# A change to a kernel

A Trainium2 kernel in raw Bass. Each change is traced through the code before it is run; then its result is given, and at the end why.

## The inputs

From the reference program:

~~~python
kernel_name = 'mk_recurrent_d2_jaxref_r4_f5de78'
~~~

The reference program's inputs, by name, type and shape:

~~~text
L0_attn_x: float32 [8, 512, 256]
L0_attn_w_qkv: float32 [768, 256]
L0_attn_w_swiglu: float32 [512, 256]
L0_attn_w_out: float32 [256, 256]
L0_ffn_router_w1: float32 [256, 128]
L0_ffn_router_w2: float32 [128, 16]
L0_ffn_w1: float32 [16, 256, 512]
L0_ffn_w2: float32 [16, 256, 512]
L0_ffn_w3: float32 [16, 512, 256]
L1_attn_ln_scale: float32 [256]
L1_attn_ln_bias: float32 [256]
L1_attn_wq: float32 [256, 256]
L1_attn_wk: float32 [256, 256]
L1_attn_wv: float32 [256, 256]
L1_ffn_Wr: float32 [256, 8]
L1_ffn_rb: float32 [8]
L1_ffn_W1: float32 [8, 256, 512]
L1_ffn_W2: float32 [8, 512, 256]
L1_ffn_W3: float32 [8, 256, 512]
L1_ffn_Ws1: float32 [256, 512]
L1_ffn_Ws2: float32 [512, 256]
L1_ffn_Ws3: float32 [256, 512]
~~~

## The kernel

This version passes the check below. Parts that the changes do not touch are left out, as marked.

~~~python
import numpy as np
import concourse.bass as bass
from concourse import mybir
from contextlib import ExitStack
F32 = mybir.dt.float32
F32R = mybir.dt.float32r
I32 = mybir.dt.int32
U32 = mybir.dt.uint32
ALU = mybir.AluOpType
ACT = mybir.ActivationFunctionType
AX = mybir.AxisListType
P = 128
NB, S, D = 8, 512, 256
NTOK = NB * S
T = S // P
# ... lines 16 to 23 left out
NH, HD = 16, 16
QH = 4
NQ = NH // QH
ROW = D + 2
LN_EPS, LN1_EPS, RMS_EPS, CUM_EPS = 1e-5, 1e-6, 1.1920929e-07, 1e-6
def at(ap, i):
    names = "abcdef"[: len(ap.shape) - 1]
    inner = " ".join(names[1:])
    return ap[bass.ds(i, 1)].rearrange(f"o {names[0]} {inner} -> (o {names[0]}) {inner}")
# ... lines 33 to 38 left out
class Steps:
    def __init__(self, eng, sem, per_turn, turn):
        self.eng, self.sem, self.per_turn, self.base, self.n = eng, sem, per_turn, turn * per_turn, 0
# ... lines 42 to 44 left out
    def wait(self, back=0):
# ... lines 46 to 51 left out
    def sb(self, name, shape, dt=F32):
        return self.ctx.enter_context(self.nc.sbuf_tensor(self.tag + name, list(shape), dt))
    def banks(self, n):
        return [self.ctx.enter_context(self.nc.psum_tensor(f"{self.tag}bank{i}", [P, 512], F32)) for i in range(n)]
    def sem(self, name):
        return self.ctx.enter_context(self.nc.semaphore(self.tag + name))
def product3(nc, out, a, b, pairs, first=True, last=True):
# ... lines 59 to 70 left out
def layer0_mixer(nc, R, k, x_b, xn_b, s0_b, f_b, xs_g, none_rows, wqkv_d, wsw_d, wout_d, rw1_d, rw2_d):
    sb, sem = R.sb, R.sem
# ... lines 73 to 79 left out
    scale, r2 = sb("scale", [P, T, 2]), sb("r2", [P, T])
# ... lines 81 to 84 left out
    B = R.banks(8)
# ... lines 86 to 99 left out
    with nc.Block() as block:
# ... lines 101 to 111 left out
            def turn(n, c):
                if n is not None:
                    sp.wait_ge(xn_done, n)
                    sp.dma_start(x[:], at(x_b, n)).then_inc(x_in, 16)
                if c is None:
                    load_weights()
                if c is not None:
                    sp.wait_ge(xn_out, (c + 1) * 16)
                    sp.wait_ge(s0_done, c)
                    sp.dma_start(xres[:], at(xn_b, c)).then_inc(xres_in, 16)
                    zero(c)
                if n is not None:
                    sp.wait_ge(xn_done, n + 1)
                    sp.dma_start(at(xn_b, n), xn[:]).then_inc(xn_out, 16)
                if c is not None:
                    sp.wait_ge(s0_done, c + 1)
                    sp.dma_start(at(s0_b, c), s0[:]).then_inc(s0_out, 16)
# ... lines 129 to 133 left out
        def _(pe):
            def turn(n, c):
# ... lines 136 to 143 left out
                if c is not None:
                    for t in range(T):
# ... lines 146 to 155 left out
                        if t:
                            before = wkv[:, 0, :] if t == 1 else sums[:, t - 2, :]
# ... lines 158 to 210 left out
        def _(act):
            def turn(n, c):
# ... lines 213 to 237 left out
                if n is not None:
# ... lines 239 to 244 left out
                    for t in range(T):
                        nc.scalar.activation(eq[:, t, :], qkv[:, t, 0:D], ACT.Exp, scale=scale[:, t, 0:1]).then_inc(eq_done, 1)
            turns(act, turn)
        @block.gpsimd
        def _(pool):
            nc.gpsimd.memset(half[:], -0.5).then_inc(half_set, 1)
            pool.wait_ge(half_set, 1)
            def turn(n, c):
# ... lines 253 to 268 left out
                own.wait()
                own.step(nc.gpsimd.tensor_tensor(s[1][:, 0:T], s[0][:, 0:T], mv[:, :, 1], ALU.mult))
                own.wait()
                land(pool, k)
                own.step(nc.gpsimd.tensor_scalar(s[2][:, 0:T], s[1][:, 0:T], RMS_EPS, None, ALU.add))
                own.wait()
                pool.wait_ge(kv_done, T * n)
                own.step(nc.gpsimd.tensor_tensor(r2[:], s[2][:, 0:T], half[:, 0:T], ALU.pow))
                own.wait()
# ... lines 278 to 282 left out
                own.wait()
# ... lines 284 to 286 left out
                own.wait()
                land(pool, k)
                own.step(nc.gpsimd.tensor_scalar(s[6], s[5], RMS_EPS, None, ALU.add))
                own.wait()
                own.step(nc.gpsimd.tensor_tensor(s[7], s[6], half[:], ALU.pow))
                own.wait()
# ... lines 293 to 295 left out
                nc.gpsimd.tensor_tensor(scale[:, :, 1], z[:, :, 1], r2[:], ALU.mult).then_inc(scale_done, 1)
# ... lines 297 to 299 left out
        def _(dve):
            def turn(n, c):
                if n is not None:
# ... lines 303 to 306 left out
                    own.wait()
# ... lines 308 to 316 left out
                if c is not None:
                    own = Steps(dve, dve2, 3 * T, c)
                    for t in range(T):
# ... lines 320 to 323 left out
                        own.wait()
                        own.step(nc.vector.scalar_tensor_tensor(den[:, t % 2, :], bank[:, 0:D], CUM_EPS, tmp[:, t % 2, :], ALU.add, ALU.add))
                        own.wait()
                        own.step(nc.vector.reciprocal(rec[:, t % 2, :], den[:, t % 2, :]))
                        own.wait()
# ... lines 329 to 363 left out
def choose_tokens(nc, R, k):
    sb, sem = R.sb, R.sem
    BE = NB * E0
    assert BE == P and 2 * CAP == P
    prob, prob2, ex = sb("prob", [P, S]), sb("prob2", [P, S]), sb("ex", [P, S])
    neg_max, total, inv = sb("neg_max", [P, 1]), sb("total", [P, 1]), sb("inv", [P, 1])
    best, place = sb("best", [P, CAP]), sb("place", [P, CAP], U32)
    row0, row0f = sb("row0", [P, 1], I32), sb("row0f", [P, 1])
    rows, share = sb("rows", [P, 2, CAP]), sb("share", [P, 2, CAP])
    wsum, wsum2, winv = sb("wsum", [P, 1]), sb("wsum2", [P, 1]), sb("winv", [P, 1])
    B = R.banks(3)
    row0_done, lgT, exp_done, listed, listedT, own_sem, placed, nm = [sem(n) for n in ("row0_done", "lgT", "exp_done", "listed", "listedT", "dve", "placed", "nm")]
    with nc.Block() as block:
# ... lines 377 to 380 left out
        def _(pe):
# ... lines 382 to 386 left out
            nc.tensor.transpose(B[2][:, 0:P], share[:].rearrange("p a c -> p (a c)"), k.ident[:]).then_inc(listedT, 1)
        @block.scalar
        def _(act):
            act.wait_ge(nm, 1)
            nc.scalar.activation(ex[:], B[0][:], ACT.Exp, bias=neg_max[:], accum_out=total[:]).then_inc(exp_done, 1)
        @block.vector
        def _(dve):
# ... lines 394 to 396 left out
            own.wait()
            own.step(nc.vector.tensor_copy(row0f[:], row0[:]))
            dve.wait_ge(lgT, 1)
            nc.vector.tensor_reduce(neg_max[:], B[0][:], AX.X, ALU.max, negate=True).then_inc(nm, 1)
            dve.wait_ge(exp_done, 1)
            own.step(nc.vector.reciprocal(inv[:], total[:]))
            own.wait()
            own.step(nc.vector.tensor_scalar(prob[:], ex[:], inv[:], None, ALU.mult))
            own.wait()
            src, dst = prob, prob2
            for r in range(CAP // 8):
                eight = best[:, 8 * r:8 * r + 8]
                own.step(nc.vector.max(eight, src[:]))
                own.wait()
                own.step(nc.vector.max_index(place[:, 8 * r:8 * r + 8], eight, src[:]))
                own.step(nc.vector.match_replace(dst[:], eight, src[:], -1.0))
                own.wait()
                src, dst = dst, src
            own.step(nc.vector.tensor_reduce(wsum[:], best[:], AX.X, ALU.add))
            own.wait()
            own.step(nc.vector.tensor_scalar(wsum2[:], wsum[:], 1e-9, None, ALU.add))
            own.wait()
            own.step(nc.vector.reciprocal(winv[:], wsum2[:]))
            own.wait()
# ... lines 421 to 423 left out
            nc.vector.tensor_scalar(rows[:, 1, :], place[:], row0f[:], None, ALU.add).then_inc(listed, 1)
# ... lines 425 to 432 left out
def layer0_experts(nc, R, k, xn_rows, f_rows, w1_d, w2_d, w3_d):
    sb, sem = R.sb, R.sem
# ... lines 435 to 442 left out
    B = R.banks(8)
# ... lines 444 to 447 left out
        sem(n) for n in ("xT_ps", "x_hi", "x_lo", "w_hi", "w_lo", "up_ps", "sg_done", "h_done", "h_hi", "h_lo", "y_ps", "y_done")]
# ... lines 449 to 454 left out
    with nc.Block() as block:
        @block.sync
        def _(sp):
            def load(e):
                for buf, src in zip(raw, (w1_d, w2_d, w3_d)):
                    sp.dma_start(buf[:], at(src, e)).then_inc(w_in, 16)
# ... lines 461 to 472 left out
            def turn(e, j, u, last):
                if not last:
                    pool.wait_ge(xT_ps, e + 1)
                    fetch(e + 1)
                pool.wait_ge(f_out, 16 * ST * e)
                land(pool, k)
                nc.gpsimd.tensor_copy(slot_b[:], col(k.slot_row, e)).then_inc(slot_b_set, 1)
                pool.wait_ge(slot_b_set, e + 1)
                pool.wait_ge(y_done, e + 1)
                land(pool, k)
                for t in range(ST):
                    nc.gpsimd.indirect_dma_start(f_rows, bass.IndirectOffsetOnAxis(slot_b[:, t:t + 1], 0), y[:, t, :], None,
                                                 compute_op=ALU.add).then_inc(f_out, 16)
# ... lines 486 to 497 left out
            def turn(e, j, u, last):
                pe.wait_ge(w_lo, 3 * (e + 1))
                pe.wait_ge(x_lo, e + 1)
                for f in range(FC):
                    gate, value = B[2 + 2 * (f % 2)], B[3 + 2 * (f % 2)]
                    pe.wait_ge(h_done, FC * e + max(f - 1, 0))
                    for bank, w in ((gate, w1), (value, w2)):
                        ins = product3(nc, bank[:, 0:S], w[u], xT, [((slice(None), c, slice(f * P, (f + 1) * P)), (slice(None), c)) for c in range(DC)])
                    ins.then_inc(up_ps, 1)
                if not last:
                    transpose_x(e + 1)
                pe.wait_ge(y_done, e)
                for t in range(ST):
                    for f in range(FC):
                        if t == 0:
                            pe.wait_ge(h_lo, FC * e + f + 1)
                        ins = product3(nc, B[6 + t // 2][:, (t % 2) * D:(t % 2 + 1) * D], hT, w3[u],
                                       [((slice(None), f, slice(t * P, (t + 1) * P)), (slice(None), f))], f == 0, f == FC - 1)
                    if t % 2 or t == ST - 1:
                        ins.then_inc(y_ps, 1)
# ... lines 518 to 520 left out
        def _(act):
            def high_w(e, u):
                act.wait_ge(w_in, 3 * 16 * (e + 1))
                for src, w in zip(raw, (w1, w2, w3)):
                    nc.scalar.activation(w[u][0][:], src[:], ACT.Copy).then_inc(w_hi, 1)
            def high_x(e):
                act.wait_ge(xT_ps, e + 1)
                act.wait_ge(up_ps, FC * e)
                for c in range(DC):
                    nc.scalar.activation(xT[0][:, c, :], B[c][:, 0:S], ACT.Copy).then_inc(x_hi, 1)
            def high_h(e, f):
# ... lines 532 to 534 left out
                nc.scalar.activation(hT[0][:, f, :], h[:, f % 2, :], ACT.Copy).then_inc(h_hi, 1)
            def turn(e, j, u, last):
                for f in range(FC):
                    act.wait_ge(up_ps, FC * e + f + 1)
                    nc.scalar.activation(sg[:, f % 2, :], B[2 + 2 * (f % 2)][:, 0:S], ACT.Silu).then_inc(sg_done, 1)
                    if f:
                        high_h(e, f - 1)
                high_h(e, FC - 1)
                if not last:
                    high_x(e + 1)
                    high_w(e + 1, 1 - u)
# ... lines 546 to 549 left out
        def _(dve):
            def low_w(e, u):
                for i, (src, w) in enumerate(zip(raw, (w1, w2, w3))):
                    dve.wait_ge(w_hi, 3 * e + i + 1)
                    nc.vector.tensor_tensor(w[u][1][:], src[:], w[u][0][:].bitcast(F32), ALU.subtract).then_inc(w_lo, 1)
# ... lines 555 to 559 left out
            def low_h(e, f):
                dve.wait_ge(h_hi, FC * e + f + 1)
                nc.vector.tensor_tensor(hT[1][:, f, :], h[:, f % 2, :], hT[0][:, f, :].bitcast(F32), ALU.subtract).then_inc(h_lo, 1)
            def turn(e, j, u, last):
                for f in range(FC):
                    dve.wait_ge(sg_done, FC * e + f + 1)
                    if f >= 2:
                        dve.wait_ge(h_lo, FC * e + f - 1)
                    nc.vector.tensor_tensor(h[:, f % 2, :], B[3 + 2 * (f % 2)][:, 0:S], sg[:, f % 2, :], ALU.mult).then_inc(h_done, 1)
                    if f:
                        low_h(e, f - 1)
                low_h(e, FC - 1)
                if not last:
                    low_x(e + 1)
                    low_w(e + 1, 1 - u)
                dve.wait_ge(f_out, 16 * ST * e)
                for t in range(ST):
                    if t % 2 == 0:
                        dve.wait_ge(y_ps, YP * e + t // 2 + 1)
                    ins = nc.vector.tensor_scalar(y[:, t, :], B[6 + t // 2][:, (t % 2) * D:(t % 2 + 1) * D],
                                                  col(k.slot_share, e)[:, t:t + 1], None, ALU.mult)
                ins.then_inc(y_done, 1)
# ... lines 582 to 584 left out
def layer1_prepare(nc, R, k, x_b, s0_b, f0_b, xn_b, v_b, fs_b, qk_d, w):
    sb, sem = R.sb, R.sem
# ... lines 587 to 597 left out
    B = R.banks(8)
# ... lines 599 to 603 left out
        sem(n) for n in ("g_done", "sg0_done", "x1_done", "veps_done", "rstd_done", "ra_done", "xn_done", "xa_done", "xas_done", "xall_done", "tr_ps", "tr_sb",
                         "lg_ps", "lg_sb", "v_set", "v_ps", "v_sb", "qk_ps", "hi_done", "lo_done", "up_ps", "sg_done", "h_done", "y_ps",
                         "y_sb", "dve1", "pool1", "half_set")]
# ... lines 607 to 613 left out
    with nc.Block() as block:
        @block.sync
        def _(sp):
            loads = [(wq, w["wq"]), (wk, w["wk"]), (wv, w["wv"]), (wr, w["Wr"]), (ws1, w["Ws1"]), (ws3, w["Ws3"]), (ws2, w["Ws2"]),
                     (lnw, w["lnw"]), (lnb, w["lnb"]), (lnw_row, w["lnw_row"]), (lnb_row, w["lnb_row"])]
            def load_x(n):
                for buf, src in ((x, x_b), (s0, s0_b), (f0, f0_b)):
                    sp.dma_start(buf[:], at(src, n)).then_inc(x_in, 16)
# ... lines 622 to 626 left out
            def turn(n, c):
                if c is not None:
                    for i in range(2 * DC):
                        u = i % 2
                        sp.wait_ge(hi_done, 2 * DC * c + i + 1)
                        sp.dma_start(at(qk_d[i], c), hi[:, u, :].bitcast(F32)).then_inc(part_out[u], 16)
                        sp.wait_ge(lo_done, 2 * DC * c + i + 1)
                        sp.dma_start(at(qk_d[2 * DC + i], c), lo[:, u, :].bitcast(F32)).then_inc(part_out[u], 16)
                    sp.wait_ge(v_sb, T * (c + 1))
                    sp.dma_start(at(v_b, c), v[:].rearrange("p t h d -> p t (h d)")).then_inc(v_out, 16)
                if n is not None:
                    sp.wait_ge(xn_done, n + 1)
                    sp.dma_start(at(xn_b, n), xn[:]).then_inc(xn_out, 16)
                    if not (isinstance(n, int) and n == LAST):
                        load_x(n + 1)
                if c is not None:
                    sp.wait_ge(y_sb, 2 * (c + 1))
                    sp.dma_start(at(fs_b, c), fs[:]).then_inc(fs_out, 16)
# ... lines 645 to 649 left out
            sp.wait_ge(xn_out, 16 * NB)
            sp.wait_ge(v_out, 16 * NB)
            sp.wait_ge(fs_out, 16 * NB)
            for u in range(2):
                sp.wait_ge(part_out[u], 4 * 16 * NB)
# ... lines 655 to 712 left out
        def _(act):
            def turn(n, c):
                if c is not None:
                    for i in range(2 * DC):
                        act.wait_ge(qk_ps, 2 * DC * c + i + 1)
                        act.wait_ge(part_out[i % 2], 2 * 16 * (DC * c + i // 2))
                        nc.scalar.activation(hi[:, i % 2, :], B[2 + i][:], ACT.Copy).then_inc(hi_done, 1)
# ... lines 720 to 742 left out
        def _(pool):
            nc.gpsimd.memset(v[:, :, :, HD:2 * HD], 0.0).then_inc(v_set, 1)
            nc.gpsimd.memset(half[:], -0.5).then_inc(half_set, 1)
            pool.wait_ge(v_set, 1)
            nc.gpsimd.memset(v[:, :, :, HD:HD + 1], 1.0).then_inc(v_set, 1)
            pool.wait_ge(half_set, 1)
            def turn(n, c):
# ... lines 750 to 757 left out
                own.wait()
                own.step(nc.gpsimd.tensor_tensor(small[:, 1, :], small[:, 0, :], mv[:, :, 1], ALU.mult))
                own.wait()
                land(pool, k)
                own.step(nc.gpsimd.tensor_scalar(small[:, 2, :], small[:, 1, :], LN1_EPS, None, ALU.add))
                own.wait()
# ... lines 764 to 777 left out
        def _(dve):
            def turn(n, c):
                if c is not None:
                    dve.wait_ge(lg_ps, c + 1)
                    nc.vector.tensor_copy(k.logits1[:, bass.ds(c, 1)].rearrange("p o t e -> p (o t e)"), B[6][:, 0:T * E1]).then_inc(lg_sb, 1)
                    for i in range(2 * DC):
                        dve.wait_ge(hi_done, 2 * DC * c + i + 1)
                        nc.vector.tensor_tensor(lo[:, i % 2, :], B[2 + i][:], hi[:, i % 2, :].bitcast(F32), ALU.subtract).then_inc(lo_done, 1)
                    dve.wait_ge(v_out, 16 * c)
                    for t in range(T):
                        dve.wait_ge(v_ps, T * c + t + 1)
                        nc.vector.tensor_copy(v[:, t, :, 0:HD], B[7 - t % 2][:, 0:D].rearrange("p (h d) -> p h d", d=HD)).then_inc(v_sb, 1)
                if n is not None:
# ... lines 791 to 799 left out
                    own.wait()
# ... lines 801 to 810 left out
                if n is not None:
# ... lines 812 to 814 left out
                    for t in range(T):
                        ins = nc.vector.tensor_scalar(xn[:, t, :], x1[:, t, :], mv[:, t, 0:1], rstd[:, t:t + 1], ALU.subtract, ALU.mult)
# ... lines 817 to 826 left out
                    for i in range(2):
                        dve.wait_ge(y_ps, 2 * c + i + 1)
                        if i == 0:
                            dve.wait_ge(fs_out, 16 * c)
                        nc.vector.tensor_copy(flat(fs[:, 2 * i:2 * i + 2, :]), B[6 + i][:]).then_inc(y_sb, 1)
            dve.wait_ge(v_set, 2)
# ... lines 833 to 913 stand in the diff
                nc.gpsimd.tensor_copy(rows[:].bitcast(I32)[:, :, D], k.token[:].rearrange("p (b t) -> p b t", t=T)[:, bass.ds(b, 1)].rearrange("p o t -> p (o t)")).then_inc(slots_set, 1)
                for i in range(TOP):
                    nc.gpsimd.tensor_copy(rows[:, :, D + 1], k.weight[:, i, :].rearrange("p (b t) -> p b t", t=T)[:, bass.ds(b, 1)].rearrange("p o t -> p (o t)")).then_inc(weight_set, 1)
                    pool.wait_ge(weight_set, TOP * b + i + 1)
                    if i == 0:
                        pool.wait_ge(slots_set, 2 * (b + 1))
                        pool.wait_ge(rows_in, 16 * (b + 1))
                    land(pool, k)
                    for t in range(T):
                        nc.gpsimd.indirect_dma_start(xs_rows, bass.IndirectOffsetOnAxis(slots[:, i, t:t + 1], 0), rows[:, t, :], None).then_inc(rows_out, 16)
                    pool.wait_ge(rows_out, (TOP * b + i + 1) * T * 16)
# ... lines 925 to 1085 stand in the diff
    row, scaled, biased = sb("row", [P, E1]), sb("scaled", [P, NT, E1]), sb("biased", [P, NT, E1])
    best, place = sb("best", [P, NT, 8]), sb("place", [P, NT, 8], U32)
    number, numberf = sb("number", [P, E1], I32), sb("numberf", [P, E1])
    group, groupf = sb("group", [P, NG], I32), sb("groupf", [P, NG])
    chosen = sb("chosen", [P, NT, TOP])
    hot = [sb(f"hot{i}", [P, NT, E1]) for i in range(TOP)]
    tmp, both, strict = sb("tmp", [P, NT, E1]), sb("both", [P, NT, E1]), sb("strict", [P, P])
# ... lines 1093 to 1097 left out
    B = R.banks(2)
# ... lines 1099 to 1101 left out
    with nc.Block() as block:
# ... lines 1103 to 1106 left out
        def _(pool):
            nc.gpsimd.iota(number[:], pattern=[[1, E1]], base=0, channel_multiplier=0).then_inc(made, 1)
            nc.gpsimd.iota(group[:], pattern=[[1, NG]], base=0, channel_multiplier=0).then_inc(made, 1)
            nc.gpsimd.tensor_tensor(strict[:], k.upper[:], k.ident[:], ALU.subtract).then_inc(made, 1)
# ... lines 1111 to 1117 left out
        def _(act):
            act.wait_ge(exp_in, 1)
            nc.scalar.activation(ex[:], lg[:], ACT.Exp).then_inc(exp_done, 1)
        @block.vector
        def _(dve):
            own = Steps(dve, own_sem, 0, 0)
            def do(ins):
                own.step(ins)
                own.wait()
# ... lines 1127 to 1132 left out
            do(v.tensor_scalar(scaled[:], k.logits1[:].rearrange("p b t e -> p (b t) e"), float(D) ** -0.5, None, ALU.mult))
# ... lines 1134 to 1136 left out
            for n in range(NT):
                own.wait(NT - 1)
                own.step(v.max_index(place[:, n, :], best[:, n, :], biased[:, n, :]))
            own.wait()
# ... lines 1141 to 1143 left out
            own.wait()
            v.tensor_tensor(both[:], hot[0][:], hot[1][:], ALU.add).then_inc(counted, 1)
            for i in range(TOP):
                do(v.tensor_tensor(tmp[:], hot[i][:], scaled[:], ALU.mult))
                do(v.tensor_reduce(lg[:, i, :], tmp[:], AX.X, ALU.add))
            do(v.tensor_tensor(top[:], lg[:, 0, :], lg[:, 1, :], ALU.max))
            for i in range(TOP):
                ins = v.tensor_tensor(lg[:, i, :], lg[:, i, :], top[:], ALU.subtract)
# ... lines 1152 to 1165 left out
            do(v.tensor_scalar(cnt[:], src[:, NT - 1, :], float(GS - 1), None, ALU.add))
# ... lines 1167 to 1183 left out
def layer1_experts(nc, R, k, xs_g, f_rows, w1_d, w2_d, w3_d):
    sb, sem = R.sb, R.sem
# ... lines 1186 to 1192 left out
    B = R.banks(8)
# ... lines 1194 to 1197 left out
        sem(n) for n in ("xT_ps", "x_hi", "x_lo", "w_hi", "w_lo", "up_ps", "sg_done", "h_done", "h_hi", "h_lo", "y_ps", "y_done")]
# ... lines 1199 to 1207 left out
    with nc.Block() as block:
        @block.sync
        def _(sp):
            def load_weights(g):
                e = sp.value_load(k.owner[0:1, bass.ds(g, 1)], min_val=0, max_val=E1 - 1)
                for buf, src in zip(raw, (w3_d, w1_d, w2_d)):
                    sp.dma_start(buf[:], at(src, e)).then_inc(w_in, 16)
            sp.dma_start(xg[:], at(xs_g, 0)).then_inc(xg_in, 16)
            load_weights(0)
            def turn(g, j, u):
                if not is_last(g):
                    sp.wait_ge(xT_ps, g + 1)
                    sp.wait_ge(marks_set, g + 1)
                    sp.dma_start(xg[:], at(xs_g, g + 1)).then_inc(xg_in, 16)
                    sp.wait_ge(w_lo, 3 * (g + 1))
                    load_weights(g + 1)
# ... lines 1224 to 1231 left out
            def turn(g, j, u):
                pool.wait_ge(f_out, 16 * GT * g)
                if not is_last(g):
                    marks(g + 1, 1 - u)
                pool.wait_ge(marks_set, g + 1)
                pool.wait_ge(y_done, g + 1)
                land(pool, k)
                for t in range(GT):
                    nc.gpsimd.indirect_dma_start(f_rows, bass.IndirectOffsetOnAxis(token[u][:, t:t + 1], 0), y[:, t, :], None,
                                                 compute_op=ALU.add).then_inc(f_out, 16)
# ... lines 1242 to 1253 left out
            def turn(g, j, u):
                pe.wait_ge(w_lo, 3 * (g + 1))
                pe.wait_ge(x_lo, g + 1)
                for f in range(FC):
                    gate, value = B[2 + 2 * (f % 2)], B[3 + 2 * (f % 2)]
                    pe.wait_ge(h_done, FC * g + max(f - 1, 0))
                    for bank, w in ((gate, w3), (value, w1)):
                        ins = product3(nc, bank[:, 0:GS], w[u], xT, [((slice(None), c, slice(f * P, (f + 1) * P)), (slice(None), c)) for c in range(DC)])
                    ins.then_inc(up_ps, 1)
                if not is_last(g):
                    transpose_x(g + 1)
                pe.wait_ge(y_done, g)
                for t in range(GT):
                    for f in range(FC):
                        if t == 0:
                            pe.wait_ge(h_lo, FC * g + f + 1)
                        ins = product3(nc, B[6 + t // 2][:, (t % 2) * D:(t % 2 + 1) * D], hT, w2[u],
                                       [((slice(None), f, slice(t * P, (t + 1) * P)), (slice(None), f))], f == 0, f == FC - 1)
                    if t % 2 or t == GT - 1:
                        ins.then_inc(y_ps, 1)
# ... lines 1274 to 1276 left out
        def _(act):
            def high_w(g, u):
                act.wait_ge(w_in, 3 * 16 * (g + 1))
                for src, w in zip(raw, (w3, w1, w2)):
                    nc.scalar.activation(w[u][0][:], src[:], ACT.Copy).then_inc(w_hi, 1)
            def high_x(g):
                act.wait_ge(xT_ps, g + 1)
                act.wait_ge(up_ps, FC * g)
                for c in range(DC):
                    nc.scalar.activation(xT[0][:, c, :], B[c][:, 0:GS], ACT.Copy).then_inc(x_hi, 1)
            def high_h(g, f):
# ... lines 1288 to 1290 left out
                nc.scalar.activation(hT[0][:, f, :], h[:, f % 2, :], ACT.Copy).then_inc(h_hi, 1)
            def turn(g, j, u):
                for f in range(FC):
                    act.wait_ge(up_ps, FC * g + f + 1)
                    nc.scalar.activation(sg[:, f % 2, :], B[2 + 2 * (f % 2)][:, 0:GS], ACT.Silu).then_inc(sg_done, 1)
                    if f:
                        high_h(g, f - 1)
                high_h(g, FC - 1)
                if not is_last(g):
                    high_x(g + 1)
                    high_w(g + 1, 1 - u)
# ... lines 1302 to 1305 left out
        def _(dve):
            def low_w(g, u):
                for i, (src, w) in enumerate(zip(raw, (w3, w1, w2))):
                    dve.wait_ge(w_hi, 3 * g + i + 1)
                    nc.vector.tensor_tensor(w[u][1][:], src[:], w[u][0][:].bitcast(F32), ALU.subtract).then_inc(w_lo, 1)
# ... lines 1311 to 1315 left out
            def low_h(g, f):
                dve.wait_ge(h_hi, FC * g + f + 1)
                nc.vector.tensor_tensor(hT[1][:, f, :], h[:, f % 2, :], hT[0][:, f, :].bitcast(F32), ALU.subtract).then_inc(h_lo, 1)
            def turn(g, j, u):
                for f in range(FC):
                    dve.wait_ge(sg_done, FC * g + f + 1)
                    if f >= 2:
                        dve.wait_ge(h_lo, FC * g + f - 1)
                    nc.vector.tensor_tensor(h[:, f % 2, :], B[3 + 2 * (f % 2)][:, 0:GS], sg[:, f % 2, :], ALU.mult).then_inc(h_done, 1)
                    if f:
                        low_h(g, f - 1)
                low_h(g, FC - 1)
                if not is_last(g):
                    low_x(g + 1)
                    low_w(g + 1, 1 - u)
                dve.wait_ge(f_out, 16 * GT * g)
                dve.wait_ge(marks_set, g + 1)
                for t in range(GT):
                    if t % 2 == 0:
                        dve.wait_ge(y_ps, YP * g + t // 2 + 1)
                    ins = nc.vector.tensor_scalar(y[:, t, :], B[6 + t // 2][:, (t % 2) * D:(t % 2 + 1) * D], weight[u][:, t:t + 1], None, ALU.mult)
                ins.then_inc(y_done, 1)
# ... lines 1338 to 1340 left out
def finish(nc, R, k, fs_b, at_b, out_b):
    sb, sem = R.sb, R.sem
# ... lines 1343 to 1350 left out
    with nc.Block() as block:
        @block.sync
        def _(sp):
            for u in range(2):
                sp.dma_start(fs[u][:], at(fs_b, u)).then_inc(in_[u], 16)
                sp.dma_start(ao[u][:], at(at_b, u)).then_inc(in_[u], 16)
            def turn(b, u, more):
                sp.wait_ge(y_done, b + 1)
                sp.dma_start(at(out_b, b), y[u][:]).then_inc(y_out[u], 16)
                if more:
                    sp.dma_start(fs[u][:], at(fs_b, b + 2)).then_inc(in_[u], 16)
                    sp.dma_start(ao[u][:], at(at_b, b + 2)).then_inc(in_[u], 16)
# ... lines 1363 to 1367 left out
            for u in range(2):
                sp.wait_ge(y_out[u], 16 * NB // 2)
        @block.scalar
        def _(act):
            with act.Fori(0, NB // 2) as j:
# ... lines 1373 to 1377 left out
        def _(dve):
            with dve.Fori(0, NB // 2) as j:
# ... lines 1380 to 1391 left out
def constants(nc, R, k):
    k.ident, k.ones, k.upper = R.sb("ident", [P, P]), R.sb("ones", [P, P]), R.sb("upper", [P, P])
# ... lines 1394 to 1396 left out
    k.logits = R.sb("logits", [P, T, NB, E0])
    k.slot_row, k.slot_share = R.sb("slot_row", [P, E0, NB * CAP // P], U32), R.sb("slot_share", [P, E0, NB * CAP // P])
    k.x1_all, k.xa_all = [R.sb(n, [P, NB, T, D]) for n in ("x1_all", "xa_all")]
    k.weight, k.slot1, k.owner = R.sb("weight", [P, TOP, NT]), R.sb("slot1", [P, NB, TOP, T], U32), R.sb("owner", [P, NG], I32)
    k.logits1 = R.sb("logits1", [P, NB, T, E1])
    k.made = made = R.sem("made")
    with nc.Block() as block:
        @block.gpsimd
        def _(pool):
            nc.gpsimd.memset(k.zeros[:], 0.0).then_inc(made, 1)
            nc.gpsimd.memset(k.ones[:], 1.0).then_inc(made, 1)
            nc.gpsimd.memset(k.ident[:], 0.0).then_inc(made, 1)
            pool.wait_ge(made, 3)
            nc.gpsimd.affine_select(out=k.ident[:], in_=k.ident[:], compare_op=ALU.not_equal, fill=1.0,
# ... lines 1411 to 1418 left out
def build(nc, a, out, phases=9):
# ... lines 1420 to 1427 left out
    fs1, at1 = scratch("fs1", [NTOK + S, D]), scratch("at1", [NTOK, D])
    xn1, v1 = scratch("xn1", [NTOK, D]), scratch("v1", [NTOK, NH * 2 * HD])
# ... lines 1430 to 1432 left out
    with ExitStack() as whole:
        constants(nc, Room(nc, whole, "c_"), k)
        with ExitStack() as ctx:
            layer0_mixer(nc, Room(nc, ctx, "m0_"), k, tiled(x), tiled(xn0), tiled(s0), tiled(f0), tiled(xs), at(tiled(fs1), NB), chunked(a["w_qkv"]), chunked(a["w_swiglu"]),
# ... lines 1437 to 1447 left out
        weights = {n: chunked(a[n]) for n in ("wq", "wk", "wv", "Wr", "Ws1", "Ws3", "Ws2")}
        weights.update(lnw=lnw.rearrange("(c p) -> p c", p=P), lnb=lnb.rearrange("(c p) -> p c", p=P),
                       lnw_row=lnw.partition_broadcast(P), lnb_row=lnb.partition_broadcast(P))
        with ExitStack() as ctx:
            layer1_prepare(nc, Room(nc, ctx, "p1_"), k, tiled(x), tiled(s0), tiled(f0), tiled(xn1), tiled(v1), tiled(fs1[0:NTOK]),
                           [qk1[i].rearrange("p (b s) -> b p s", s=S) for i in range(4 * DC)], weights)
# ... lines 1454 to 1460 stand in the diff
        with ExitStack() as ctx:
            layer1_route(nc, Room(nc, ctx, "r1_"), k, a["rb"].partition_broadcast(P))
        with ExitStack() as ctx:
            layer1_attention(nc, Room(nc, ctx, "a1_"), k, qk_v, v_v, o_v, tiled(xn1), xs)
        if phases < 5:
            return
# ... lines 1467 to 1479 left out
def kernel(**inputs):
# ... lines 1481 to 1485 left out
    out = nc.dram_tensor("out", (NB, S, D), F32, kind="ExternalOutput").ap()
# ... lines 1487 to 1489 left out
~~~

## The check

Each version is built for the chip and then run in the instruction-level simulator with its race detector on. The run must end, and the outputs must be finite and agree with the reference within bounds. A version can fail by a data race, a semaphore race, a deadlock, NaN or inf, wrong values, a read of memory that it has not written, or a refusal by the build. The simulator fills memory that was never written with NaN and refuses most reads of bytes that still belong to an earlier tile.

## Change 1, to the kernel above

~~~diff
--- before.py
+++ after.py
@@ -833,81 +833,66 @@
             turns(dve, turn)
 def layer1_attention(nc, R, k, qk_v, v_v, o_v, xn_b, xs_rows):
     sb, sem = R.sb, R.sem
-    R4, M0 = 4 * HD, 96
-    KR = M0 + 2
-    qa = [sb(f"qa{i}", [P, QH, S], F32R) for i in range(NQ)]
-    ka = [sb(f"ka{i}", [P, QH, S], F32R) for i in range(NQ)]
+    HALF, K1 = 64, 3 * HD
+    KR = K1 + 2
+    G, NU = NB * NQ, 8
+    qa = [sb(f"qa{i}", [P, 2, S], F32R) for i in range(NQ)]
+    ka = [sb(f"ka{i}", [P, 2, S], F32R) for i in range(NQ)]
     va = [sb(f"va{i}", [P, T, QH * 2 * HD]) for i in range(NQ)]
-    prob = [sb(f"prob{i}", [P, QH, 2, S]) for i in range(2)]
+    prob = [sb(f"prob{i}", [P, QH, S]) for i in range(T)]
     neg_max = sb("neg_max", [P, 2, QH * T])
     mh, ml = sb("mh", [QH * T, P], F32R), sb("ml", [QH * T, P], F32R)
     oT, den, o = sb("oT", [P, S]), sb("den", [P, T * QH]), sb("o", [P, T, QH, HD])
     rows, slots = sb("rows", [P, T, ROW]), sb("slots", [P, TOP, T], U32)
     rows_in, rows_out, slots_set, weight_set = sem("rows_in"), sem("rows_out"), sem("slots_set"), sem("weight_set")
     B = R.banks(8)
+    MB, SB, OB, TB = B[0:3], B[3:6], B[6], B[7]
     q_in = [sem(f"q_in{i}") for i in range(NQ)]
     m_in = [sem(f"m_in{i}") for i in range(NQ)]
-    q_set, k_set, p1_ps, mx_done, mT_ps, mh_done, ml_done, s_ps, p_done, pv_ps, oT_sb, oT_ps, den_done, o_done, o_out = [
-        sem(n) for n in ("q_set", "k_set", "p1_ps", "mx_done", "mT_ps", "mh_done", "ml_done", "s_ps", "p_done", "pv_ps", "oT_sb", "oT_ps",
+    k_set, p1_ps, mx_done, mT_ps, mh_done, ml_done, s_ps, p_done, pv_ps, oT_sb, oT_ps, den_done, o_done, o_out = [
+        sem(n) for n in ("k_set", "p1_ps", "mx_done", "mT_ps", "mh_done", "ml_done", "s_ps", "p_done", "pv_ps", "oT_sb", "oT_ps",
                          "den_done", "o_done", "o_out")]
-    NU = 8
-    def batches(eng, first, turn, last):
-        first()
-        for q in range(NQ):
-            turn(0, q, True)
-        with eng.Fori(1, NB - 1) as b:
-            for q in range(NQ):
-                turn(b, q, True)
-        for q in range(NQ):
-            turn(NB - 1, q, False)
-        last()
-    def before(b, q):
-        if q:
-            return b, q - 1
-        return None if isinstance(b, int) and b == 0 else (b - 1, NQ - 1)
-    def ahead(b, q, d, more):
-        if q + d < NQ:
-            return b, q + d
-        return (b + 1, q + d - NQ) if more else None
+    def side(s):
+        return HALF * s
     with nc.Block() as block:
         @block.sync
         def _(sp):
-            def load(b, q):
-                for r in range(4):
-                    sp.dma_start(qa[q][r * HD:(r + 1) * HD].bitcast(F32), at(qk_v[r // 2][0][q], b)).then_inc(q_in[q], 16)
-                    sp.dma_start(ka[q][r * HD:(r + 1) * HD].bitcast(F32), at(qk_v[r % 2][1][q], b)).then_inc(q_in[q], 16)
-                sp.dma_start(va[q][:], at(v_v[q], b)).then_inc(q_in[q], 16)
-            def max_rows(b, q):
-                g = b * NQ + q
+            def load(g):
+                b, q = divmod(g, NQ)
+                for s in range(2):
+                    for r, l in enumerate((0, 0, 1)):
+                        sp.dma_start(qa[q][side(s) + r * HD:side(s) + (r + 1) * HD].bitcast(F32), qk_v[l][0][q][s][b]).then_inc(q_in[q], 16)
+                    for r, l in enumerate((0, 1, 0)):
+                        sp.dma_start(ka[q][side(s) + r * HD:side(s) + (r + 1) * HD].bitcast(F32), qk_v[l][1][q][s][b]).then_inc(q_in[q], 16)
+                sp.dma_start(va[q][:], v_v[q][b]).then_inc(q_in[q], 16)
+            def max_rows(g):
+                q = g % NQ
                 sp.wait_ge(mh_done, g + 1)
-                sp.dma_start(qa[q][M0:M0 + 1].bitcast(F32), mh[:].bitcast(F32)).then_inc(m_in[q], 16)
+                for s in range(2):
+                    sp.dma_start(qa[q][side(s) + K1:side(s) + K1 + 1].bitcast(F32), mh[8 * s:8 * s + 8].bitcast(F32)).then_inc(m_in[q], 16)
                 sp.wait_ge(ml_done, g + 1)
-                sp.dma_start(qa[q][M0 + 1:M0 + 2].bitcast(F32), ml[:].bitcast(F32)).then_inc(m_in[q], 16)
-            def first():
-                for q in range(NQ):
-                    load(0, q)
-                max_rows(0, 0)
-            def store(b, q):
-                sp.wait_ge(o_done, b * NQ + q + 1)
+                for s in range(2):
+                    sp.dma_start(qa[q][side(s) + K1 + 1:side(s) + KR].bitcast(F32), ml[8 * s:8 * s + 8].bitcast(F32)).then_inc(m_in[q], 16)
+            def store(g):
+                sp.wait_ge(o_done, g + 1)
                 with nc.allow_non_contiguous_dma(reason="four heads of each row"):
-                    sp.dma_start(at(o_v[q], b), o[:].rearrange("p t h d -> p t (h d)")).then_inc(o_out, 16)
-            def turn(b, q, more):
-                one, prev = ahead(b, q, 1, more), before(b, q)
-                if prev and (more or q == 0):
-                    sp.wait_ge(pv_ps, 2 * (prev[0] * NQ + prev[1] + 1))
-                    load(prev[0] + 1, prev[1])
-                if one:
-                    max_rows(*one)
-                if prev:
-                    store(*prev)
-            batches(sp, first, turn, lambda: store(NB - 1, NQ - 1))
-            sp.wait_ge(o_out, 16 * NB * NQ)
+                    sp.dma_start(o_v[g % NQ][g // NQ], o[:].rearrange("p t h d -> p t (h d)")).then_inc(o_out, 16)
+            sp.wait_ge(k_set, 1)
+            for g in range(NQ):
+                load(g)
+            max_rows(0)
+            for g in range(G):
+                if g and g - 1 + NQ < G:
+                    sp.wait_ge(pv_ps, 2 * g)
+                    load(g - 1 + NQ)
+                if g + 1 < G:
+                    max_rows(g + 1)
+                if g:
+                    store(g - 1)
+            store(G - 1)
+            sp.wait_ge(o_out, 16 * G)
         @block.gpsimd
         def _(pool):
-            for i in range(NQ):
-                ins = nc.gpsimd.memset(qa[i][R4:M0].bitcast(F32), 0.0)
-            ins.then_inc(q_set, 1)
-            pool.wait_ge(q_set, 1)
             with pool.Fori(0, NB) as b:
                 pool.dma_start(rows[:, :, 0:D], at(xn_b, b)).then_inc(rows_in, 16)
                 nc.gpsimd.tensor_copy(slots[:], col(k.slot1, b)).then_inc(slots_set, 1)
@@ -925,161 +910,142 @@
                     land(pool, k)
         @block.tensor
         def _(pe):
-            def scores1(g, q, h, t, wait):
-                s = g * QH * T + h * T + t
-                if wait:
-                    pe.wait_ge(mx_done, s - 1)
-                nc.tensor.matmul(B[t % 2][:], qa[q][0:M0, h, t * P:(t + 1) * P], ka[q][0:M0, h, :], start=True, stop=True).then_inc(p1_ps, 1)
-            def half1(b, q, second, i):
-                g = b * NQ + q
-                if not second and i == 0:
-                    pe.wait_ge(q_in[q], 9 * 16 * (b + 1))
-                h = (2 if second else 0) + i // 2
-                for t in (2 * (i % 2), 2 * (i % 2) + 1):
-                    scores1(g, q, h, t, not (isinstance(g, int) and g == 0 and h == 0 and t < 2))
-            def transpose_max(b, q):
-                g = b * NQ + q
-                pe.wait_ge(mx_done, QH * T * (g + 1))
-                if not (isinstance(g, int) and g < 2):
-                    pe.wait_ge(o_done, g - 2)
-                nc.tensor.transpose(B[7][0:QH * T, 0:P], neg_max[:, q % 2, :], k.ident[:]).then_inc(mT_ps, 1)
-            def weigh(b, q, jp):
-                g = b * NQ + q
+            def maxima(g, m):
+                q, (p, t) = g % NQ, divmod(m, T)
+                if g == 0 and m == 0:
+                    pe.wait_ge(k_set, 1)
+                if m == 0:
+                    pe.wait_ge(q_in[q], 13 * 16 * (g // NQ + 1))
+                c = 2 * (NU * g + m)
+                if c >= 2:
+                    pe.wait_ge(mx_done, c - 1)
+                for s in range(2):
+                    rows = slice(side(s), side(s) + K1)
+                    nc.tensor.matmul(MB[(c + s) % 3][:], qa[q][rows, p, t * P:(t + 1) * P], ka[q][rows, p, :], start=True, stop=True).then_inc(p1_ps, 1)
+            def scores(g, u):
+                q, (j, p) = g % NQ, divmod(u, 2)
+                if u == 0:
+                    pe.wait_ge(m_in[q], 4 * 16 * (g // NQ + 1))
+                c = 2 * (NU * g + u)
+                if c >= 2:
+                    pe.wait_ge(p_done, c - 1)
+                for s in range(2):
+                    rows = slice(side(s), side(s) + KR)
+                    nc.tensor.matmul(SB[(c + s) % 3][:], ka[q][rows, p, j * P:(j + 1) * P], qa[q][rows, p, :], start=True, stop=True).then_inc(s_ps, 1)
+            def weigh(g, jp):
                 if jp == 0:
                     pe.wait_ge(oT_sb, g)
-                pe.wait_ge(p_done, NU * g + 4 * (jp + 1))
-                for jj in range(2):
-                    j = 2 * jp + jj
+                pe.wait_ge(p_done, 2 * NU * g + 8 * (jp + 1))
+                for j in (2 * jp, 2 * jp + 1):
                     for h in range(QH):
                         rows = slice(32 * h, 32 * h + 32)
-                        ins = nc.tensor.matmul(B[6][rows, :], va[q][:, j, rows], prob[jp][:, h, jj, :], start=j == 0, stop=j == T - 1,
+                        ins = nc.tensor.matmul(OB[rows, :], va[g % NQ][:, j, rows], prob[j][:, h, :], start=j == 0, stop=j == T - 1,
                                                tile_position=(0, 32 * h))
                 ins.then_inc(pv_ps, 1)
-            def transpose_o(b, q, one):
-                g = b * NQ + q
+            def transpose_max(g):
+                pe.wait_ge(mx_done, 2 * NU * (g + 1))
+                if g >= 2:
+                    pe.wait_ge(o_done, g - 1)
+                nc.tensor.transpose(TB[0:QH * T, 0:P], neg_max[:, g % 2, :], k.ident[:]).then_inc(mT_ps, 1)
+            def transpose_o(g):
                 pe.wait_ge(oT_sb, g + 1)
-                if one:
-                    pe.wait_ge(ml_done, g + 3)
-                else:
+                pe.wait_ge(ml_done, min(g + 3, G))
+                if g == G - 1:
                     pe.wait_ge(o_done, g)
                 for t in range(T):
-                    ins = nc.tensor.transpose(B[7][:, t * P:(t + 1) * P], oT[:, t * P:(t + 1) * P], k.ident[:])
+                    ins = nc.tensor.transpose(TB[:, t * P:(t + 1) * P], oT[:, t * P:(t + 1) * P], k.ident[:])
                 ins.then_inc(oT_ps, 1)
-            def first():
-                pe.wait_ge(q_set, 1)
-                pe.wait_ge(k_set, 1)
-                for i in range(4):
-                    half1(0, 0, False, i)
-                for i in range(4):
-                    half1(0, 0, True, i)
-                transpose_max(0, 0)
-                for i in range(4):
-                    half1(0, 1, False, i)
-            def turn(b, q, more):
-                g = b * NQ + q
-                one, two, prev = ahead(b, q, 1, more), ahead(b, q, 2, more), before(b, q)
-                pe.wait_ge(m_in[q], 2 * 16 * (b + 1))
+            for m in range(NU):
+                maxima(0, m)
+            transpose_max(0)
+            for m in range(4):
+                maxima(1, m)
+            for g in range(G):
                 for u in range(NU):
-                    jp, h = u // QH, u % QH
-                    if prev or u > 1:
-                        pe.wait_ge(p_done, NU * g + u - 1)
-                    for jj in range(2):
-                        j = 2 * jp + jj
-                        ins = nc.tensor.matmul(B[2 + 2 * (u % 2) + jj][:], ka[q][0:KR, h, j * P:(j + 1) * P], qa[q][0:KR, h, :], start=True, stop=True)
-                    ins.then_inc(s_ps, 1)
-                    if u < 4 and one:
-                        half1(*one, True, u)
-                    if u >= 4 and two:
-                        half1(*two, False, u - 4)
-                    if u == 1 and prev:
-                        weigh(*prev, 1)
-                    if u == 4 and one:
-                        transpose_max(*one)
+                    scores(g, u)
+                    if u < 4 and g + 1 < G:
+                        maxima(g + 1, 4 + u)
+                    if u >= 4 and g + 2 < G:
+                        maxima(g + 2, u - 4)
+                    if u == 1 and g:
+                        weigh(g - 1, 1)
+                    if u == 4 and g + 1 < G:
+                        transpose_max(g + 1)
                     if u == 5:
-                        weigh(b, q, 0)
-                        if prev:
-                            transpose_o(*prev, one)
-            def last():
-                weigh(NB - 1, NQ - 1, 1)
-                transpose_o(NB - 1, NQ - 1, None)
-            batches(pe, first, turn, last)
+                        weigh(g, 0)
+                        if g:
+                            transpose_o(g - 1)
+            weigh(G - 1, 1)
+            transpose_o(G - 1)
         @block.scalar
         def _(act):
-            def copy_o(b, q):
-                g = b * NQ + q
+            def copy_o(g):
                 act.wait_ge(pv_ps, 2 * (g + 1))
                 act.wait_ge(oT_ps, g)
-                nc.scalar.activation(oT[:], B[6][:], ACT.Copy).then_inc(oT_sb, 1)
-            def turn(b, q, more):
-                g = b * NQ + q
-                prev = before(b, q)
+                nc.scalar.activation(oT[:], OB[:], ACT.Copy).then_inc(oT_sb, 1)
+            for g in range(G):
                 for u in range(NU):
-                    jp, h = u // QH, u % QH
-                    act.wait_ge(s_ps, NU * g + u + 1)
-                    if h == 0 and prev:
-                        act.wait_ge(pv_ps, 2 * g + jp - 1)
-                    for jj in range(2):
-                        ins = nc.scalar.activation(prob[jp][:, h, jj, :], B[2 + 2 * (u % 2) + jj][:], ACT.Exp, scale=float(D) ** -0.5)
-                    ins.then_inc(p_done, 1)
-                    if u == 3 and prev:
-                        copy_o(*prev)
-            batches(act, lambda: None, turn, lambda: copy_o(NB - 1, NQ - 1))
+                    j, p = divmod(u, 2)
+                    c = 2 * (NU * g + u)
+                    if g and u % 4 == 0:
+                        act.wait_ge(pv_ps, 2 * (g - 1) + u // 4 + 1)
+                    for s in range(2):
+                        act.wait_ge(s_ps, c + s + 1)
+                        nc.scalar.activation(prob[j][:, 2 * p + s, :], SB[(c + s) % 3][:], ACT.Exp, scale=float(D) ** -0.5).then_inc(p_done, 1)
+                    if u == 3 and g:
+                        copy_o(g - 1)
+            copy_o(G - 1)
         @block.vector
         def _(dve):
             for i in range(NQ):
-                nc.vector.memset(ka[i][R4:M0].bitcast(F32), 0.0)
-                ins = nc.vector.memset(ka[i][M0:KR].bitcast(F32), 1.0)
+                for s in range(2):
+                    ins = nc.vector.memset(ka[i][side(s) + 32:side(s) + 64].bitcast(F32), 1.0)
             ins.then_inc(k_set, 1)
-            def maxima(b, q, second, i):
-                g = b * NQ + q
-                h = (2 if second else 0) + i // 2
-                for t in (2 * (i % 2), 2 * (i % 2) + 1):
-                    s = g * QH * T + h * T + t
-                    dve.wait_ge(p1_ps, s + 1)
-                    nc.vector.tensor_reduce(neg_max[:, q % 2, h * T + t:h * T + t + 1], B[t % 2][:], AX.X, ALU.max, negate=True).then_inc(mx_done, 1)
-            def split_max(b, q):
-                g = b * NQ + q
+            def maxima(g, m):
+                p, t = divmod(m, T)
+                c = 2 * (NU * g + m)
+                if m == 0 and g >= 2:
+                    dve.wait_ge(mT_ps, g - 1)
+                for s in range(2):
+                    at_ = 8 * s + T * p + t
+                    dve.wait_ge(p1_ps, c + s + 1)
+                    nc.vector.tensor_reduce(neg_max[:, g % 2, at_:at_ + 1], MB[(c + s) % 3][:], AX.X, ALU.max, negate=True).then_inc(mx_done, 1)
+            def split_max(g):
                 dve.wait_ge(mT_ps, g + 1)
-                if not (isinstance(g, int) and g == 0):
-                    pb = (b, q - 1) if q else (b - 1, NQ - 1)
-                    dve.wait_ge(m_in[pb[1]], 2 * 16 * (pb[0] + 1))
-                nc.vector.tensor_copy(mh[:], B[7][0:QH * T, 0:P]).then_inc(mh_done, 1)
+                if g:
+                    dve.wait_ge(m_in[(g - 1) % NQ], 4 * 16 * ((g - 1) // NQ + 1))
+                nc.vector.tensor_copy(mh[:], TB[0:QH * T, 0:P]).then_inc(mh_done, 1)
                 dve.wait_ge(mh_done, g + 1)
-                nc.vector.tensor_tensor(ml[:], B[7][0:QH * T, 0:P], mh[:].bitcast(F32), ALU.subtract).then_inc(ml_done, 1)
-            def first():
-                for i in range(4):
-                    maxima(0, 0, False, i)
-                for i in range(4):
-                    maxima(0, 0, True, i)
-                split_max(0, 0)
-                for i in range(4):
-                    maxima(0, 1, False, i)
-            def divide(b, q):
-                g = b * NQ + q
+                nc.vector.tensor_tensor(ml[:], TB[0:QH * T, 0:P], mh[:].bitcast(F32), ALU.subtract).then_inc(ml_done, 1)
+            def divide(g):
                 dve.wait_ge(oT_ps, g + 1)
-                v = B[7][:].rearrange("p (t h d) -> p (t h) d", t=T, h=QH)
+                v = TB[:].rearrange("p (t h d) -> p (t h) d", t=T, h=QH)
                 nc.vector.reciprocal(den[:], v[:, :, HD]).then_inc(den_done, 1)
                 dve.wait_ge(den_done, g + 1)
                 dve.wait_ge(o_out, 16 * g)
                 nc.vector.tensor_tensor(o[:].rearrange("p t h d -> p (t h) d"), v[:, :, 0:HD],
                                         den[:].unsqueeze(2).broadcast_to([P, T * QH, HD]), ALU.mult).then_inc(o_done, 1)
-            def turn(b, q, more):
-                one, two, prev = ahead(b, q, 1, more), ahead(b, q, 2, more), before(b, q)
-                if one:
-                    for i in range(4):
-                        maxima(*one, True, i)
-                if two:
-                    maxima(*two, False, 0)
-                if one:
-                    split_max(*one)
-                if two:
-                    maxima(*two, False, 1)
-                if prev:
-                    divide(*prev)
-                if two:
-                    maxima(*two, False, 2)
-                    maxima(*two, False, 3)
-            batches(dve, first, turn, lambda: divide(NB - 1, NQ - 1))
+            for m in range(NU):
+                maxima(0, m)
+            split_max(0)
+            for m in range(4):
+                maxima(1, m)
+            for g in range(G):
+                if g + 1 < G:
+                    for m in range(4, NU):
+                        maxima(g + 1, m)
+                if g + 2 < G:
+                    maxima(g + 2, 0)
+                if g + 1 < G:
+                    split_max(g + 1)
+                if g + 2 < G:
+                    maxima(g + 2, 1)
+                if g:
+                    divide(g - 1)
+                if g + 2 < G:
+                    maxima(g + 2, 2)
+                    maxima(g + 2, 3)
+            divide(G - 1)
 def layer1_route(nc, R, k, rb_row):
     sb, sem = R.sb, R.sem
     assert TOP == 2
@@ -1454,7 +1420,7 @@
         if phases < 4:
             return
         parts = qk1.rearrange("(l a c) p n -> l a (c p) n", l=2, a=2)
-        qk_v = [[[parts[l, i, q * QH * HD:(q + 1) * QH * HD].rearrange("(h d) (b s) -> b d h s", d=HD, s=S) for q in range(NQ)]
+        qk_v = [[[[parts[l, i, q * QH * HD:(q + 1) * QH * HD].rearrange("(p s d) (b n) -> s b d p n", s=2, d=HD, n=S)[s] for s in range(2)] for q in range(NQ)]
                  for i in range(2)] for l in range(2)]
         v_v = [tiled(v1[:, q * QH * 2 * HD:(q + 1) * QH * 2 * HD]) for q in range(NQ)]
         o_v = [tiled(at1[:, q * QH * HD:(q + 1) * QH * HD]) for q in range(NQ)]
~~~

### Trace

1. The hunks, in order.
- Head: `qa`, `ka` become `[P, 2, S]` with two sides at partitions 0 and 64; K1 = 48, KR = 50, G = 32; `prob` becomes four `[P, 4, S]` tiles; MB = B[0:3], SB = B[3:6], OB = B[6], TB = B[7]; `q_set` goes.
- SP: 13 DMAs per `load`, 4 per `max_rows`, a new `wait_ge(k_set, 1)`, unrolled loops.
- Pool: the `qa` memset and its `q_set` wait go.
- PE: `maxima` and `scores` write two row tiles into rotating banks; new waits in `weigh`, `transpose_max`, `transpose_o`.
- ACT: one Exp per bank, `p_done` per instruction.
- DVE: `ka` memset to 1.0 on partitions 32:64 and 96:128; new `neg_max` column index; new `mT_ps` wait.
- `build`: `qk_v` split by side.

2. Shapes and first writes. `qk_v[l][i][q][s][b]` is `[16, 2, 512]`, as is the destination slice. Head index is 2p + s, which matches `prob[j][:, 2 * p + s, :]` and `va` columns 32h. q rows are (hi, hi, lo), k rows (hi, lo, hi); only lo·lo is dropped. `qa` rows 0:48 come from `load`, 48 and 49 from `max_rows`; `scores` reads 0:50, so the removed memset leaves no unwritten row. `ka` rows 48, 49 keep 1.0; rows 32:48 are written by the memset and then by the load, ordered by `sp.wait_ge(k_set, 1)`. Operands start at 0 or 64, memsets at 32 and 96. `at_ = 8s + 4p + t`, so `mh[8s:8s+8]` flattens as (p, t, 128) into `[1, 2, 512]`. Counts: 13 × 16 on `q_in`, 4 × 16 on `m_in`, both whole totals.

3. MB rotation. Matmul number n = c + s writes MB[n % 3], last read by reduce n − 3, which needs `mx_done` ≥ n − 2. At c = 2 the wait is 1; matmul 2 has a fresh bank, matmul 3 needs 1. At c = 16 the wait is 15; matmul 17 needs 15. At the last, c = 510, the wait 509 covers matmul 511. PE and DVE both visit c in ascending order: (1, 0..3), (1, 4..7), (2, 0..3). Can two row tiles meet in one bank? Writer n − 3 finished before its reduce, so no.

4. SB rotation. The same arithmetic holds with `p_done`, c − 1, and ACT waits `s_ps` ≥ c + s + 1 per bank. `weigh(g, 0)` waits 16g + 8, the Exps of u = 0..3, which fill `prob[0]`, `prob[1]`; `weigh(g, 1)` waits 16g + 16. Overwrites: at g = 1, u = 0 ACT waits `pv_ps` ≥ 1 (weigh(0,0)); at u = 4, ≥ 2 (weigh(0,1), which reads `prob[2]`, `prob[3]`). Both close.

5. Reload of `qa`, `ka`, `va`. At g = 1, `wait_ge(pv_ps, 2)` precedes `load(4)` into slot 0. weigh(0,1) follows scores(0,·) and maxima(0,·); the Trainium skill, "TensorE: Matmul & The Clock Gate", states that matmuls end in program order. `max_rows(4)` is issued at g = 3, after that same wait. Last load: g = 28, `load(31)`. `mh` reuse is held by `m_in` of g − 1 in `split_max`.

6. `neg_max` reuse. maxima(2, 0) on DVE waits `mT_ps` ≥ 1, transpose_max(0). transpose_max(g) waits `mx_done` ≥ 16(g + 1), all sixteen columns.

7. TB users in PE order: TM(0), TM(1) in turn 0, TM(2) and TO(0) in turn 1, TM(3) and TO(1) in turn 2. DVE order: split(0); turn 0 split(1); turn 1 split(2), divide(0); turn 2 split(3), divide(1).
- TM(1) overwrites what split(0) read. It waits `mx_done` ≥ 32, and scores(0,0) earlier waited `m_in[0]` ≥ 64, whose DMAs waited `ml_done` ≥ 1. Ordered.
- TM(2): scores(1,0) waited `m_in[1]`, hence `ml_done` ≥ 2. Its wait `o_done` ≥ 1 is taken up in step 8.
- TO(0) waits `ml_done` ≥ min(3, 32) = 3, split(2), which DVE runs in turn 1 after TM(2). TO(30) waits 32, split(31), run in turn 30. TO(30) is issued in turn 31, which has no TM; it overwrites the TO(29) data that divide(29) reads in turn 30, after split(31), so `ml_done` does not cover it. This is a possible late race, unless another chain covers it.

8. The `o_done` wait in `transpose_max`. The passing line is `pe.wait_ge(o_done, g - 2)`; the new one is `pe.wait_ge(o_done, g - 1)` under `if g >= 2`. Which count does TB need? TM(3) follows TO(0) and must wait for divide(0), `o_done` ≥ 1 = g − 2. So g − 2 is the needed value, and g − 1 asks for one more. Can it be met? The only increment of `o_done` is the last line of `divide`.
- Turn 0, u = 4: transpose_max(1), g < 2, no wait.
- Turn 1, u = 4: transpose_max(2) executes `wait_ge(o_done, 1)`, which needs divide(0).
- divide(0) begins with `dve.wait_ge(oT_ps, 1)`.
- `oT_ps` is incremented only in `transpose_o`; transpose_o(0) is issued in turn 1 at u = 5, `if g: transpose_o(g - 1)`, behind the u = 4 wait on the same PE stream.
- DVE does not even reach divide(0): in turn 1 split_max(2) stands before it and waits `mT_ps` ≥ 3, which is TM(2) itself.
PE waits for DVE and DVE for PE. The cycle exists on every schedule.

9. Does anything fail or stall earlier? Turn 0: scores(0,0) needs `m_in[0]` ≥ 64, from max_rows(0) after split(0): met. maxima(2,0) needs `q_in[2]` ≥ 208, loaded up front. weigh(0,0) waits `oT_sb` ≥ 0 and `p_done` ≥ 8. Turn 1: scores(1,0) needs `p_done` ≥ 15 and `m_in[1]`; SP at g = 0 issues max_rows(1) after split(1), which follows maxima(2,0) on DVE: met. ACT at u = 0 has `pv_ps` = 1. weigh(0,1) at u = 1 brings `pv_ps` to 2. copy_o(0) reads OB after that; the next OB write waits `oT_sb` ≥ 1. scores(1,4) needs `p_done` ≥ 23, reachable. maxima(3,0), c = 48, needs `mx_done` ≥ 47, the first reduce of (2,7) in DVE turn 1, before split(2): met. PE therefore arrives at transpose_max(2) with no unordered access found. SP meanwhile issues load(4) and blocks in max_rows(2) on `mh_done` ≥ 3; ACT blocks on `s_ps` at u = 5.

10. Space and operands. `qa`, `ka` halve; `prob` is 4 × 8 KiB, the same 32 KiB; eight banks as before. Each DVE instruction has at most one PSUM input. On Pool, only the `qa` memset and its `q_set` wait went, and its loop does not touch `qa`.

11. Weighing. The cycle of step 8 is certain and is met in turn 1, before the possible TB race at turn 31. Steps 2 to 6, 9 and 10 show no earlier race, unwritten read or illegal operand. The forecast is a hang with PE at `wait_ge(o_done, 1)` and DVE at `wait_ge(mT_ps, 3)`.

Verdict before the run: it deadlocks (chance of passing: 2 in 100).

### Result

The version deadlocked.

~~~text
DeadlockException: Deadlock detected!
simulate(): machine quiescent with 21 timeline(s) still parked — deadlock:
  core 0 I-3236: parked on SemWait { wait: SyncWait { sync_type: semaphore, id: 221, ant_name: Some("a1_mh_done"), wait_mode: sem_ge_imm, wait_value: Some(3), wait_reg: None }, receive_overhead_ns: 0 }
  core 0 I-4096: parked on SemWait { wait: SyncWait { sync_type: semaphore, id: 229, ant_name: Some("a1_o_done"), wait_mode: sem_ge_imm, wait_value: Some(1), wait_reg: None }, receive_overhead_ns: 29 }
  core 0 I-6506: parked on SemWait { wait: SyncWait { sync_type: semaphore, id: 223, ant_name: Some("a1_s_ps"), wait_mode: sem_ge_imm, wait_value: Some(27), wait_reg: None }, receive_overhead_ns: 8 }
[cut]
~~~

## Trying a fix

Step 8 found it: the message's `a1_o_done` ≥ 1 is transpose_max(2), `a1_mh_done` ≥ 3 max_rows(2), `a1_s_ps` ≥ 27 ACT at g = 1, u = 5; the rest is cut. The count becomes g - 2. With that count nothing covers step 7's transpose_o(30), so it gets its `o_done` wait too.

~~~diff
--- before.py
+++ after.py
@@ -946,10 +946,10 @@
                 pe.wait_ge(mx_done, 2 * NU * (g + 1))
                 if g >= 2:
-                    pe.wait_ge(o_done, g - 1)
+                    pe.wait_ge(o_done, g - 2)
                 nc.tensor.transpose(TB[0:QH * T, 0:P], neg_max[:, g % 2, :], k.ident[:]).then_inc(mT_ps, 1)
             def transpose_o(g):
                 pe.wait_ge(oT_sb, g + 1)
                 pe.wait_ge(ml_done, min(g + 3, G))
-                if g == G - 1:
+                if g >= G - 2:
                     pe.wait_ge(o_done, g)
                 for t in range(T):
~~~

transpose_max(3) now asks for divide(0), whose transpose_o(0) PE issued a turn earlier, so the cycle is gone; the same holds for every later g. transpose_o(30) waits for 30 divides, the last fed by transpose_o(29), so that wait can be met and closes the late race. No later turn has run yet, so a hidden fault in bank rotation or in values remains the main risk. Chance of passing: 85 in 100.

The patched version passed the check.

The pass confirms that the cycle is gone and that every turn ends; the patched version was not run on a chip. Both hunks cure: `g - 2` covers the divide that last read TB, and at g = 2 the wait for 0 is met at once. The second hunk was not tested alone, so the race at `transpose_o(30)` is not proven by a run. Nothing of the change is given up.

## Why change 1 failed

A wait cannot be met by an increment that depends on an instruction behind it on the same engine's stream; the rule comes from the code. Before the change, `pe.wait_ge(o_done, g - 2)` asked only for a divide whose transpose PE had already issued.

The second hunk, by the code, has its own rule: PE may overwrite TB only after a wait that covers its last reader, directly or through a chain of waits. The old `else` branch gave that wait whenever `one` was None, so in both closing transposes.

A chip would hang too: the Trainium skill, "Debugging Trainium Hangs", names unsatisfiable semaphore waits as a cause.

The trace in hindsight. Step 8 decided it, with the cycle and the count g − 2, and the pass shows that this count is enough. Step 9's stopping points match the message. Step 11's DVE wait on `mT_ps` 3 follows from the code but is not among the printed lines of the message. Step 7 left the TB race at `transpose_o(30)` open: with the count of `transpose_max` lowered to g − 2 the printed waits show no covering chain, and the patched version adds the `o_done` ≥ 30 wait; the race itself was never run. The patched version keeps the layouts and rotations of steps 2 to 6, so the simulator accepts them.

To carry over. When a software-pipelined schedule is rewritten with new indices, compare each cross-engine wait count with the old one and find the instruction that supplies it: it must not depend on anything later in the waiting engine's stream. Check the first and last turns of a shared PSUM bank separately, where guards switch waits on and off.
